# A change to a kernel

A Trainium2 kernel in raw Bass for eight cores. Each change is traced through the code before it is run; then its result is given, and at the end why.

## The inputs

From the reference program:

~~~python
kernel_name = 'mk_seq_preln_d1_jaxref_2048_12f9f8'
def setup_inputs(seed: int = 0):
    np.random.seed(seed)
    _w = jnp.asarray
    def _L0_attn_setup():
        import jax, jax.numpy as jnp
        import numpy as np
        D_MODEL = 2048
        NUM_HEADS = 32
        NUM_KV_HEADS = 8
        HEAD_DIM = D_MODEL // NUM_HEADS
        KV_DIM = NUM_KV_HEADS * HEAD_DIM
        key = jax.random.key(seed)
        ks = jax.random.split(key, 9)
        s = 1.0 / np.sqrt(D_MODEL)
        x = jax.random.normal(ks[0], (4, 1024, D_MODEL), dtype=jnp.float32)
        Wq = jax.random.uniform(ks[1], (D_MODEL, D_MODEL), jnp.float32, -s, s)
        bq = jax.random.uniform(ks[2], (D_MODEL,), jnp.float32, -s, s)
        Wk = jax.random.uniform(ks[3], (D_MODEL, KV_DIM), jnp.float32, -s, s)
        bk = jax.random.uniform(ks[4], (KV_DIM,), jnp.float32, -s, s)
        Wv = jax.random.uniform(ks[5], (D_MODEL, KV_DIM), jnp.float32, -s, s)
        bv = jax.random.uniform(ks[6], (KV_DIM,), jnp.float32, -s, s)
        Wo = jax.random.uniform(ks[7], (D_MODEL, D_MODEL), jnp.float32, -s, s)
        bo = jax.random.uniform(ks[8], (D_MODEL,), jnp.float32, -s, s)
        return {'x': x, 'Wq': Wq, 'bq': bq, 'Wk': Wk, 'bk': bk, 'Wv': Wv, 'bv': bv, 'Wo': Wo, 'bo': bo}
    _L0_attn_in = _L0_attn_setup()
    def _L0_ffn_setup():
        import jax, jax.numpy as jnp
        import numpy as np
        ZERO_POINT = 128.0
        def _dequant(wq, scale):
            return (wq.astype(jnp.float32) - ZERO_POINT) * scale[:, None]
        key = jax.random.key(seed)
        ks = jax.random.split(key, 7)
        H, I = (2048, 8192)
        B, S = (2, 2048)
        hidden_state = jax.random.normal(ks[0], (B, S, H), dtype=jnp.float32)
        gate_w = jax.random.randint(ks[1], (I, H), 0, 256, dtype=jnp.int32)
        up_w = jax.random.randint(ks[2], (I, H), 0, 256, dtype=jnp.int32)
        down_w = jax.random.randint(ks[3], (H, I), 0, 256, dtype=jnp.int32)
        gate_scale = jax.random.uniform(ks[4], (I,), dtype=jnp.float32) * 0.02
        up_scale = jax.random.uniform(ks[5], (I,), dtype=jnp.float32) * 0.02
        down_scale = jax.random.uniform(ks[6], (H,), dtype=jnp.float32) * 0.02
        return {'hidden_state': hidden_state, 'gate_w': gate_w, 'gate_scale': gate_scale, 'up_w': up_w, 'up_scale': up_scale, 'down_w': down_w, 'down_scale': down_scale}
    _L0_ffn_in = _L0_ffn_setup()
    _d = {
        "L0_attn_x": _L0_attn_in["x"],
        "L0_attn_Wq": _L0_attn_in["Wq"],
        "L0_attn_bq": _L0_attn_in["bq"],
        "L0_attn_Wk": _L0_attn_in["Wk"],
        "L0_attn_bk": _L0_attn_in["bk"],
        "L0_attn_Wv": _L0_attn_in["Wv"],
        "L0_attn_bv": _L0_attn_in["bv"],
        "L0_attn_Wo": _L0_attn_in["Wo"],
        "L0_attn_bo": _L0_attn_in["bo"],
        "L0_ffn_gate_w": _L0_ffn_in["gate_w"],
        "L0_ffn_gate_scale": _L0_ffn_in["gate_scale"],
        "L0_ffn_up_w": _L0_ffn_in["up_w"],
        "L0_ffn_up_scale": _L0_ffn_in["up_scale"],
        "L0_ffn_down_w": _L0_ffn_in["down_w"],
        "L0_ffn_down_scale": _L0_ffn_in["down_scale"],
    }
    _x0 = _d["L0_attn_x"]
    _d["L0_attn_x"] = jax.random.normal(jax.random.fold_in(jax.random.key(seed), 1), (4, 2048, 2048), dtype=_x0.dtype)
    del _x0
    return _d
~~~

## The kernel

This version passes the check below. Parts that the changes do not touch are left out, as marked.

~~~python
import numpy as np
import ml_dtypes
import concourse.bass as bass
import concourse.mybir as mybir
from concourse.bass_utils import run_bass_kernel_spmd
from contextlib import ExitStack
F32 = mybir.dt.float32
BF16 = mybir.dt.bfloat16
I32 = mybir.dt.int32
U8 = mybir.dt.uint8
AF = mybir.ActivationFunctionType
ALU = mybir.AluOpType
AX = mybir.AxisListType
P = 128
D = 2048
S = 2048
TOK = 1024
KVD = 512
NH, NKV, HD = 32, 8, 64
II = 8192
EPS = 1e-5
KB = 1024
ARENA_BYTES = 203 * KB
def _pair_of_head(h):
    j2, r = divmod(h, 8)
    if r < 4:
        return 4 * j2 + r, 0
    return 4 * j2 + (r - 4), 64
def _heads_of_pair(pj):
    j2, i = divmod(pj, 4)
    return 8 * j2 + i, 8 * j2 + 4 + i
def build_program():
    nc = bass.Bass("TRN2", target_bir_lowering=False)
    xt = nc.dram_tensor("xt", [S, D], F32, kind="ExternalInput")
    wq = nc.dram_tensor("wq", [16, P, D], F32, kind="ExternalInput")
    wk = nc.dram_tensor("wk", [P, II], F32, kind="ExternalInput")
    wv = nc.dram_tensor("wv", [P, II], F32, kind="ExternalInput")
    wo = nc.dram_tensor("wo", [4, P, II], F32, kind="ExternalInput")
    bq2 = nc.dram_tensor("bq2", [P, 16], F32, kind="ExternalInput")
    bk2 = nc.dram_tensor("bk2", [P, 4], F32, kind="ExternalInput")
    bvb = nc.dram_tensor("bvb", [P, KVD], F32, kind="ExternalInput")
    bob = nc.dram_tensor("bob", [P, D], F32, kind="ExternalInput")
    gwt = nc.dram_tensor("gwt", [32, P, 4096], I32, kind="ExternalInput")
    uwt = nc.dram_tensor("uwt", [32, P, 4096], I32, kind="ExternalInput")
    dwt = nc.dram_tensor("dwt", [4, 8, P, 4096], I32, kind="ExternalInput")
    gs2 = nc.dram_tensor("gs2", [P, 64], F32, kind="ExternalInput")
    us2 = nc.dram_tensor("us2", [P, 64], F32, kind="ExternalInput")
    dsb_d = nc.dram_tensor("dsb", [P, D], F32, kind="ExternalInput")
    ident_d = nc.dram_tensor("ident", [P, P], BF16, kind="ExternalInput")
    out_d = nc.dram_tensor("out", [TOK, D], F32, kind="ExternalOutput")
    x2d = nc.dram_tensor("x2d", [TOK, D], F32, kind="Internal")
    hmd = nc.dram_tensor("hmd", [12, P, D], BF16, kind="Internal")
    with ExitStack() as ctx:
        def sbuf(name, shape, dtype):
            return ctx.enter_context(nc.sbuf_tensor(name, shape, dtype))
        def psum(name, shape, dtype):
            return ctx.enter_context(nc.psum_tensor(name, shape, dtype))
        arena = sbuf("arena", [P, ARENA_BYTES], U8)
        vb = arena.bitcast(BF16)
        vf = arena.bitcast(F32)
        def bfv(off, cols):
            return vb[:, off // 2: off // 2 + cols]
        def f32v(off, cols):
            return vf[:, off // 4: off // 4 + cols]
# ... lines 65 to 73 left out
        PS_A = psum("PS_A", [P, 1024], F32)
        PS_B = psum("PS_B", [P, 1024], F32)
        PS_C = psum("PS_C", [P, 1024], F32)
        PS_D = psum("PS_D", [P, 1024], F32)
        PS_TR = PS_D.bitcast(BF16)
        SEM = {}
        for _s in (["XDC", "XDI", "BOB", "WK", "WV"]
# ... lines 81 to 90 left out
            SEM[_s] = ctx.enter_context(nc.semaphore(_s))
        PE = SEM["PE"]
        ACT = SEM["ACT"]
        DVE = SEM["DVE"]
        GP = SEM["GP"]
        EL = {"t": [], "v": [], "s": [], "y": [], "g": []}
        C = dict(pe=0, act=0, dve=0, gp=0)
        DC = {k: 0 for k in SEM}
        def y_dma(sname, out, in_):
            s = SEM[sname]
            EL["y"].append(lambda e, o=out, i=in_:
                           e.dma_start(o, i).then_inc(s, 16))
            DC[sname] += 16
            return DC[sname]
        def g_dma(sname, out, in_):
            s = SEM[sname]
            EL["g"].append(lambda e, o=out, i=in_:
                           e.dma_start(o, i).then_inc(s, 16))
            DC[sname] += 16
            return DC[sname]
        def _wait(lst, sem, val):
            if val > 0:
                if isinstance(sem, str):
                    sem = SEM[sem]
                lst.append(lambda e, s=sem, v=val: e.wait_ge(s, v))
        def t_wait(sem, val):
            _wait(EL["t"], sem, val)
        def v_wait(sem, val):
            _wait(EL["v"], sem, val)
        def s_wait(sem, val):
            _wait(EL["s"], sem, val)
        def y_wait(sem, val):
            _wait(EL["y"], sem, val)
        def g_wait(sem, val):
            _wait(EL["g"], sem, val)
        def mm(out, l, r, start, stop, inc=False, skip=False):
            if inc:
                C['pe'] += 1
                EL["t"].append(lambda e, o=out, ll=l, rr=r, a=start, b=stop, k=skip:
                               e.matmul(o, ll, rr, start=a, stop=b,
                                        skip_group_check=k).then_inc(PE, 1))
            else:
                EL["t"].append(lambda e, o=out, ll=l, rr=r, a=start, b=stop, k=skip:
                               e.matmul(o, ll, rr, start=a, stop=b,
                                        skip_group_check=k))
            return C['pe']
        def t_trans(out, in_, inc=False):
            if inc:
                C['pe'] += 1
                EL["t"].append(lambda e, o=out, i=in_:
                               e.transpose(o, i, identb[:]).then_inc(PE, 1))
            else:
                EL["t"].append(lambda e, o=out, i=in_:
                               e.transpose(o, i, identb[:]))
            return C['pe']
# ... lines 146 to 158 left out
        def v_op(name, *args, inc=False, chain=False):
            if chain:
                v_wait(DVE, C['dve'])
            if inc:
                C['dve'] += 1
                EL["v"].append(lambda e, n=name, a=args:
                               getattr(e, n)(*a).then_inc(DVE, 1))
            else:
                EL["v"].append(lambda e, n=name, a=args: getattr(e, n)(*a))
            return C['dve']
        def g_op(name, *args):
            C['gp'] += 1
            EL["g"].append(lambda e, n=name, a=args:
                           getattr(e, n)(*a).then_inc(GP, 1))
            return C['gp']
        HT_KB = {0: 82, 1: 0, 2: 66, 3: 130}
        def HT(b, c):
            return bfv((HT_KB[b] + c) * KB, 512)
        def HT_all(b):
            return bfv(HT_KB[b] * KB, 16 * 512).rearrange("p (c n) -> p c n", c=16)
        def KT(j2):
            return bfv((16 + 4 * j2) * KB, 2048)
        def V128(t):
            return bfv((32 + 2 * t) * KB, 1024)
        def CTXT(qh, dc):
            return bfv((66 + 16 * qh + dc) * KB, 512)
        WK = bfv(98 * KB, II)
        WV = bfv(114 * KB, II)
        def WQ(i):
            return bfv((130 + 4 * (i % 4)) * KB, D)
        XT_KB = [146, 154, 170, 178]
        def XT(g):
            return f32v(XT_KB[g % 4] * KB, D)
        def HB(g):
            return bfv((186 + 4 * (g % 3)) * KB, D)
        def PT(n):
            return bfv((146 + 2 * (n % 8)) * KB, 1024)
        def QT(grp, i):
            return bfv((162 + 4 * (grp % 2) + i) * KB, 512)
        def CTU(u):
            return f32v((170 + 4 * (u % 2)) * KB, 1024)
        REC = f32v(178 * KB, 1024)
        BOB = f32v(182 * KB, D)
        def XC(w):
            return f32v((190 + 2 * (w % 4)) * KB, 512)
        def half(ps, i):
            return ps[:, (i % 2) * 512:(i % 2) * 512 + 512]
# ... lines 206 to 210 left out
        ORDER = [8, 9, 10, 11, 12, 13, 14, 15, 0, 1, 2, 3, 4, 5, 6, 7]
        xd_x, dve_mv, act_r, dve_n, pe_tr = {}, {}, {}, {}, {}
        ev0, ev1, pe_v, dve_v1, pe_k, act_k = {}, {}, {}, {}, {}, {}
        xd_consts = [0]
        def ld_x(g):
            y_wait(DVE, dve_n.get(g - 4, 0))
            xd_x[g] = ("XD%d" % (g % 4), y_dma(
                "XD%d" % (g % 4), XT(g), xt[ORDER[g] * P:(ORDER[g] + 1) * P, :]))
            if g == 2:
                y_dma("XDC", bvbb[:], bvb[:])
            if g == 3:
                y_dma("XDC", bk2b[:], bk2[:])
                y_dma("XDC", bq2b[:], bq2[:])
                y_dma("XDC", gs2b[:], gs2[:])
                xd_consts[0] = y_dma("XDC", us2b[:], us2[:])
        def rstd(k):
            s_wait(DVE, dve_mv[k])
            s_act(mv[k % 8][:, 2:3], mv[k % 8][:, 1:2], AF.Ln,
                  bias=epsb[:], inc=True)
            act_r[k] = s_act(mv[k % 8][:, 3:4], mv[k % 8][:, 2:3], AF.Exp,
                             scale=-0.5, inc=True, chain=True)
        def normalise(k, dst, src):
            v_wait(ACT, act_r[k])
            dve_n[k] = v_op("tensor_scalar", dst, src, mv[k % 8][:, 0:1],
                            mv[k % 8][:, 3:4], ALU.subtract, ALU.mult, inc=True)
        def stats1(g):
            v_wait(*xd_x[g])
            for c in range(4):
                v_op("bn_stats", bns[g % 8][:, c * 6:(c + 1) * 6],
                     XT(g)[:, c * 512:(c + 1) * 512], inc=True)
            dve_mv[g] = v_op("bn_aggr", mv[g % 8][:, 0:2], bns[g % 8][:],
                             inc=True, chain=True)
            rstd(g)
        def norm1(g):
            v_wait(PE, pe_tr.get((g - 3, 1), 0))
            normalise(g, HB(g), XT(g))
        def tr1(g):
            if g == 0:
                t_wait("XDI", xd_ident)
            t_wait(DVE, dve_n[g])
            for h in range(2):
                if g:
                    t_wait(*((DVE, ev0[g - 1]), (ACT, ev1[g - 1]))[h])
                for c in range(8):
                    c8 = h * 8 + c
                    t_trans(PS_TR[:, h * 1024 + c * P:h * 1024 + (c + 1) * P],
                            HB(g)[:, c8 * P:(c8 + 1) * P], inc=(c == 7))
                pe_tr[(g, h)] = C['pe']
        def trdst(g, h):
            b, bt = divmod(ORDER[g], 4)
            return (HT_all(b)[:, h * 8:(h + 1) * 8, bt * P:(bt + 1) * P],
                    PS_TR[:, h * 1024:(h + 1) * 1024]
                    .rearrange("p (c n) -> p c n", c=8))
        def trev(g):
            v_wait(PE, pe_tr[(g, 0)])
            ev0[g] = v_op("tensor_copy", *trdst(g, 0), inc=True)
            s_wait(PE, pe_tr[(g, 1)])
            ev1[g] = s_act(*trdst(g, 1), AF.Copy, inc=True)
        def vproj(g):
            b, bt = divmod(ORDER[g], 4)
            if g == 0:
                t_wait("WV", wd_wv)
            t_wait(DVE, max(ev0[g], dve_v1.get(g - 2, 0)))
            t_wait(ACT, ev1[g])
            for c in range(16):
                mm(half(PS_A, g), HT(b, c)[:, bt * P:(bt + 1) * P],
                   WV[:, c * 512:(c + 1) * 512], start=(c == 0), stop=(c == 15),
                   inc=(c == 15))
            pe_v[g] = C['pe']
        def vev(g):
            if g == 0:
                v_wait("XDC", xd_consts[0])
            v_wait(PE, pe_v[g])
            dve_v1[g] = v_op(
                "tensor_add",
                V128(ORDER[g]).rearrange("p (k n) -> p k n", k=8)[:, :, 0:64],
                half(PS_A, g).rearrange("p (k n) -> p k n", k=8),
                bvbb.rearrange("p (k n) -> p k n", k=8), inc=True)
        def kproj(i):
            b, m = ORDER[4 * (i // 4)] // 4, i % 4
            if i == 0:
                t_wait("WK", wd_wk)
                s_wait("XDC", xd_consts[0])
            g = 4 * (i // 4) + 3
            t_wait(DVE, ev0[g])
            t_wait(ACT, max(ev1[g], act_k.get(i - 2, 0)))
            for c in range(16):
                mm(half(PS_B, i), WK[:, c * 512 + m * P:c * 512 + (m + 1) * P],
                   HT(b, c), start=(c == 0), stop=(c == 15), inc=(c == 15))
            pe_k[i] = C['pe']
        def kev(i):
            b, m = ORDER[4 * (i // 4)] // 4, i % 4
            s_wait(PE, pe_k[i])
            act_k[i] = s_act(KT(m)[:, b * 512:(b + 1) * 512], half(PS_B, i),
                             AF.Identity, bias=bk2b[:, m:m + 1], inc=True)
        QLOC = [0, 2, 1, 3]
        wd_wq, pe_q, dve_q = {}, {}, {}
        def qmi(k):
            return 4 * ((k // 4) % 4) + QLOC[k % 4]
        def ld_wq(k):
            wd_wq[k] = ("WQ%d" % (k % 4),
                        g_dma("WQ%d" % (k % 4), WQ(k), wq[qmi(k), :, :]))
        def q_mm(k, c, ps):
            mm(ps, WQ(k)[:, c * P:(c + 1) * P], HT(k // 16, c),
               start=(c == 0), stop=(c == 15), inc=(c == 15))
            pe_q[k] = C['pe']
        def q_ev(k, ps):
            v_wait(PE, pe_q[k])
            for hh in range(2):
                pj, base = _pair_of_head(2 * qmi(k) + hh)
                dve_q[k] = v_op(
                    "tensor_scalar_add", QT(k // 4, pj % 4)[base:base + 64, :],
                    ps[hh * 64:(hh + 1) * 64, :],
                    bq2b[hh * 64:(hh + 1) * 64, qmi(k):qmi(k) + 1], inc=(hh == 1))
# ... lines 325 to 377 left out
        def ld_wo(i, n, kb):
            wd_wo[i] = ("WO%d" % (i % 4), g_dma("WO%d" % (i % 4),
                                                bfv(kb * KB, II), wo[n, :, :]))
        units = [(qh, pj) for qh in range(2) for pj in range(16)]
        act_e, pe_s, pe_x, dve_ct, dve_nm = {}, {}, {}, {}, {}
        XSCHED = {4: [0], 5: [1, 2], 6: [3], 7: [4, 5]}
        for s_ in range(8, 18):
            XSCHED[s_] = [s_ - 2]
        def scores(n):
            u, kc = divmod(n, 16)
            qh, pj = units[u]
            j2, i = divmod(pj, 4)
            grp = u // 4
            ps = (PS_A, PS_B)[n % 2]
            if n == 0:
                t_wait(DVE, dve_0)
                t_wait(ACT, act_0)
            t_wait(ACT, act_e.get(n - 2, 0))
            if kc == 0 and i == 0 and grp:
                t_wait(DVE, dve_q[4 * grp + 3])
            mm(ps[:, 0:512], KT(j2)[0:64, kc * P:(kc + 1) * P],
               QT(grp, i)[0:64, :], start=True, stop=True)
            mm(ps[:, 512:1024], KT(j2)[64:128, kc * P:(kc + 1) * P],
               QT(grp, i)[64:128, :], start=True, stop=True, inc=True)
            pe_s[n] = C['pe']
            if n == 0:
                s_wait(DVE, dve_0)
            s_wait(PE, pe_s[n])
            act_e[n] = s_act(PT(n), ps[:], AF.Exp, scale=0.125, inc=True)
        def context(u, kc):
            j2 = units[u][1] // 4
            n = 16 * u + kc
            if n == 0:
                t_wait(GP, gp_ones)
            t_wait(ACT, act_e[n])
            if kc == 0:
                t_wait(DVE, dve_ct.get(u - 1, 0))
            for hh in range(2):
                mm(PS_C[:, hh * 512:(hh + 1) * 512],
                   V128(kc)[:, (2 * j2 + hh) * P:(2 * j2 + hh + 1) * P],
                   PT(n)[:, hh * 512:(hh + 1) * 512],
                   start=(kc == 0), stop=(kc == 15), inc=(hh == 1))
            pe_x[n] = C['pe']
        def divide(u):
            qh, pj = units[u]
            v_wait(PE, pe_x[16 * u + 15])
            v_wait(DVE, dve_nm.get(u - 2, 0))
            dve_ct[u] = v_op("tensor_copy", CTU(u), PS_C[:], inc=True)
            v_wait(DVE, max(dve_ct[u], dve_nm.get(u - 1, 0)))
            for hh in range(2):
                cs = slice(hh * 512, hh * 512 + 512)
                r = v_op("reciprocal", REC[0:64, cs], CTU(u)[64:128, cs], inc=True)
            for hh, h in enumerate(_heads_of_pair(pj)):
                cs = slice(hh * 512, hh * 512 + 512)
                b = (h % 2) * 64
                if hh == 0:
                    v_wait(DVE, r)
                dve_nm[u] = v_op("tensor_mul", CTXT(qh, h // 2)[b:b + 64, :],
                                 CTU(u)[0:64, cs], REC[0:64, cs], inc=True)
        fill_free = {}
        fill_n = [0]
        xd_xc, gp_xc, xd_x2c, pe_w, dve_w2, dve_bn = {}, {}, {}, {}, {}, {}
        def fill_bank():
            k = fill_n[0]
            fill_n[0] += 1
            if k >= 2:
                t_wait(DVE, fill_free[k - 2])
            return k, half(PS_D, k)
        def q_tile(k):
            f, ps = fill_bank()
            t_wait(*wd_wq[k])
            for c in range(16):
                q_mm(k, c, ps)
                if c == 15:
                    q_ev(k, ps)
                    fill_free[f] = dve_q[k]
                    if k + 4 < 32:
                        g_wait(PE, pe_q[k])
                        ld_wq(k + 4)
                    elif k == 31:
                        g_wait(PE, pe_q[k])
                        ld_wo(4, 0, 0)
                        ld_wo(5, 1, 130)
                yield
        def ld_xc(w):
            if w >= 4:
                y_wait("X2C%d" % (w % 4), xd_x2c[w - 4])
            n, tm = divmod(w, 4)
            xd_xc[w] = ("XC%d" % (w % 4), y_dma(
                "XC%d" % (w % 4), XC(w),
                xt[tm * P:(tm + 1) * P, n * 512:(n + 1) * 512]))
        def bo_xc(w):
            g_wait(*xd_xc[w])
            if w == 0:
                g_wait("BOB", xd_bob)
            n = w // 4
            gp_xc[w] = g_op("tensor_tensor", XC(w), XC(w),
                            BOB[:, n * 512:(n + 1) * 512], ALU.add)
        WO_KB = {0: 98, 1: 114, 2: 98, 3: 114}
        def w_tile(w):
            n, tm = divmod(w, 4)
            f, ps = fill_bank()
            bo_xc(w)
            t_wait(*wd_wo[n])
            t_wait(DVE, dve_nm[15])
            for dc in range(16):
                mm(ps, CTXT(0, dc)[:, tm * P:(tm + 1) * P],
                   bfv(WO_KB[n] * KB, II)[:, dc * 512:(dc + 1) * 512],
                   start=(dc == 0), stop=(dc == 15), inc=(dc == 15))
                if dc == 15:
                    pe_w[w] = C['pe']
                    v_wait(PE, pe_w[w])
                    v_wait(GP, gp_xc[w])
                    dve_w2[w] = v_op("tensor_tensor", XC(w), ps, XC(w), ALU.add,
                                     inc=True)
                    fill_free[f] = dve_w2[w]
                    v_wait(DVE, dve_w2[w])
                    dve_bn[w] = v_op("bn_stats", bns[tm][:, n * 6:(n + 1) * 6],
                                     XC(w), inc=True)
                    y_wait(DVE, dve_bn[w])
                    xd_x2c[w] = y_dma(
                        "X2C%d" % tm, x2d[tm * P:(tm + 1) * P,
                                          n * 512:(n + 1) * 512], XC(w))
                    if w + 4 < 16:
                        ld_xc(w + 4)
                    if w in (3, 7):
                        g_wait(PE, pe_w[w])
                        ld_wo(2 + w // 4, 2 + w // 4, WO_KB[2 + w // 4])
                yield
        def filler():
            for k in range(4, 20):
                yield from q_tile(k)
            k, w = 20, 0
            for pat in ("QQWQQWW", "QWQWQWQ", "QWQWQWQ", "WWWWWWW"):
                for c in pat:
                    if c == "Q":
                        yield from q_tile(k)
                        k += 1
                    else:
                        yield from w_tile(w)
                        w += 1
        F0 = [1, 1, 3, 2, 1, 0, 1, 0, 1, 1, 1, 1, 1, 1, 1, 0]
        F1 = [2, 1, 4, 4, 2, 0, 2, 0, 2, 2, 1, 2, 2, 1, 2, 1]
        FU0 = [0] * 8 + [2] * 8
        g_wait(PE, pe_0)
        ld_wo(0, 0, 98)
        ld_wo(1, 1, 114)
        fill = filler()
        for n in range(514):
            u, s = divmod(n, 16)
            if n < 512:
                scores(n)
            for uu, ss in ((u - 1, s + 16), (u, s)):
                if 0 <= uu < 32:
                    for kc in XSCHED.get(ss, ()):
                        context(uu, kc)
                        if kc == 15:
                            divide(uu)
            if n < 512:
                for _ in range((FU0 if u == 0 else F0 if u < 16 else F1)[s]):
                    next(fill)
            if n == 16 * 16:
                y_wait(PE, pe_0)
                for w in range(4):
                    ld_xc(w)
        for _ in fill:
            raise AssertionError
        def blk(kb, cols=512):
            return bfv(kb * KB, cols)
        SEQ = [0, 1, 4, 2, 5, 3, 6, 7]
        XR_KB = {0: 16, 1: 24, 4: 32, 2: 40, 5: 170, 3: 16, 6: 24, 7: 16}
        XR_PREV = {3: 0, 6: 1, 7: 3}
        def XR(tm):
            return f32v(XR_KB[tm] * KB, D)
        def HB2(tm):
            return bfv((198, 146)[SEQ.index(tm) % 2] * KB, D)
        XS_KB = {4: 32, 3: 40, 6: 48, 7: 56, 1: 150}
        def XS(j):
            return bfv(XS_KB[j] * KB, 4096)
        RAW_KB = [190, 98, 106, 114]
        def RAW(i):
            return bfv(RAW_KB[i % 4] * KB, 4096)
        SUM_KB = [158, 122]
        SUM_IDX = {5: 0, 1: 1, 2: 2, 7: 3, 6: 4}
        def SUM(i, j):
            return bfv((SUM_KB[i % 2] + 2 * SUM_IDX[j]) * KB, 1024)
        def WT(s):
            return f32v((132 + 4 * s) * KB, 512)
        def VT(s):
            return f32v((134 + 4 * s) * KB, 512)
        GS_IDX = {11: 0, 12: 1, 21: 2, 22: 3}
        def GSL(j):
            return bfv((140 + GS_IDX[j]) * KB, 512)
        PSALL = [PS_A, PS_B, PS_C, PS_D]
        def BK(i):
            return PSALL[i // 2][:, (i % 2) * 512:(i % 2) * 512 + 512]
        H2_KB = {(0, 0): 66, (1, 0): 74, (0, 1): 82, (1, 1): 90}
        def B_(hh, th):
            return bfv(H2_KB[(hh, th)] * KB, 4096).rearrange("p (c n) -> p c n", c=8)
        def xsv(j):
            return XS(j).rearrange("p (c n) -> p c n", c=8)
        hm_free = ([0 + 4 * i for i in range(8)] + [170 + 4 * i for i in range(5)])
        hm_home = {}
        for p_ in range(12):
            hm_home[p_] = [hm_free[p_] + b for b in range(4)]
        later = ([kb + b for kb in hm_free for b in range(4)]
                 + list(range(144, 150)) + [64, 65] + list(range(198, 203))
                 + list(range(74, 90)))
        late_first = later[48:] + later[:48]
        for p_ in range(12, 32):
            hm_home[p_] = late_first[4 * (p_ - 12):4 * (p_ - 12) + 4]
        reload_kb = [32 + 4 * i for i in range(8)] + [150 + 4 * i for i in range(4)]
        def HM(p, isub, th):
            return blk(hm_home[p][isub * 2 + th])
        raw_dma, pe_m, act_cen, dve_sum = {}, {}, {}, {}
        def load_raw(i):
            if i < 64:
                src = (gwt if i % 2 == 0 else uwt)[i // 2, :, :]
            else:
                src = dwt[(i - 64) // 8, DGRP[(i - 64) % 8], :, :]
            raw_dma[i] = ("RW%d" % (i % 4), g_dma("RW%d" % (i % 4), RAW(i), src))
        DGRP = [3, 4, 5, 6, 7, 0, 1, 2]
        def center(i, q):
            if q == 0:
                s_wait(*raw_dma[i])
            v = RAW(i)[:, q * 1024:(q + 1) * 1024]
            act_cen[i] = s_act(v, v, AF.Copy, bias=-128.0, inc=True)
        SUMS = {5: (0, 1, "add"), 1: (0, 3, "add"), 2: (2, 3, "add"),
                7: (1, 3, "subtract"), 6: (2, 0, "subtract")}
        def wsum(i, j):
            qa, qb, op = SUMS[j]
            v_wait(ACT, act_cen[i])
            v_wait(PE, pe_m.get((i - 2, j), 0))
            r = RAW(i)
            dve_sum[(i, j)] = v_op(
                "tensor_tensor", SUM(i, j), r[:, qa * 1024:(qa + 1) * 1024],
                r[:, qb * 1024:(qb + 1) * 1024], ALU_OF[op], inc=True)
        ALU_OF = {"add": ALU.add, "subtract": ALU.subtract}
        xd_xr, pe_wo, dve_x2, gp_xr, xd_x2o = {}, {}, {}, {}, {}
        pe_t2, act_t2, dve_xs = {}, {}, {}
        PS3 = [PS_A, PS_B, PS_C]
        WO2 = [bfv(kb * KB, II) for kb in (0, 130, 98, 114)]
        XRS = {16: 0, 24: 1, 32: 2, 40: 3, 170: 4}
        def n2(tm):
            return 16 + tm
        def ld_xr(tm):
            s = XRS[XR_KB[tm]]
            if tm == 0:
                y_wait(PE, pe_s[447])
            if tm == 1:
                y_wait(PE, pe_s[511])
            if tm in (4, 2):
                y_wait(PE, pe_x[511])
            if tm == 5:
                y_wait(DVE, dve_nm[31])
            if tm in XR_PREV:
                y_wait(DVE, dve_n[n2(XR_PREV[tm])])
            if tm < 4:
                y_wait("X2C%d" % tm, xd_x2c[12 + tm])
                src = x2d
            else:
                src = xt
            xd_xr[tm] = ("XR%d" % s, y_dma("XR%d" % s, XR(tm),
                                           src[tm * P:(tm + 1) * P, :]))
            if tm >= 4:
                g_wait(*xd_xr[tm])
                gp_xr[tm] = g_op("tensor_tensor", XR(tm), XR(tm), BOB, ALU.add)
        def wo_mm(tm, h, dcs):
            for dc in dcs:
                if tm == 4 and h == 0:
                    t_wait(DVE, dve_nm[31 if dc in (13, 15) else 30])
                for n in range(2):
                    mm(PS3[(2 * (tm - 4) + h) % 3][:, n * 512:n * 512 + 512],
                       CTXT(1, dc)[:, (tm - 4) * P:(tm - 3) * P],
                       WO2[2 * h + n][:, dc * 512:(dc + 1) * 512],
                       start=(dc == 0), stop=(dc == 15), inc=(dc == 15 and n == 1))
            pe_wo[(tm, h)] = C['pe']
        DC4 = [d for d in range(16) if d not in (13, 15)]
        def wo_tile(tm):
            if tm == 4:
                t_wait(ACT, act_e[511])
                t_wait(*wd_wo[4])
                t_wait(*wd_wo[5])
                wo_mm(4, 0, DC4)
                t_wait(*wd_wo[3])
                wo_mm(4, 1, DC4)
                wo_mm(4, 0, (13, 15))
                wo_mm(4, 1, (13, 15))
                return
            for h in range(2):
                idx = 2 * (tm - 4) + h
                t_wait(DVE, dve_ct[31] if idx == 2 else
                       dve_x2[(4 + (idx - 3) // 2, (idx - 3) % 2)])
                wo_mm(tm, h, range(16))
        def x2_tile(tm):
            for h in range(2):
                ps = PS3[(2 * (tm - 4) + h) % 3]
                v_wait(PE, pe_wo[(tm, h)])
                v_wait(GP, gp_xr[tm])
                sl = slice(h * 1024, h * 1024 + 1024)
                dve_x2[(tm, h)] = v_op("tensor_tensor", XR(tm)[:, sl], ps[:],
                                       XR(tm)[:, sl], ALU.add, inc=True)
                v_wait(DVE, dve_x2[(tm, h)])
                for c in (2 * h, 2 * h + 1):
                    bn = v_op("bn_stats", bns[tm][:, c * 6:(c + 1) * 6],
                              XR(tm)[:, c * 512:(c + 1) * 512], inc=True)
            y_wait(DVE, dve_x2[(tm, 1)])
            s = XRS[XR_KB[tm]]
            xd_x2o[tm] = y_dma("X2O%d" % s, x2d[tm * P:(tm + 1) * P, :], XR(tm))
            return bn
        def aggr2(tm, bn):
            v_wait(DVE, bn)
            dve_mv[n2(tm)] = v_op("bn_aggr", mv[tm][:, 0:2], bns[tm][:], inc=True)
            rstd(n2(tm))
        def norm2(tm):
            i = SEQ.index(tm)
            if tm < 4:
                v_wait(*xd_xr[tm])
            if i >= 2:
                v_wait(PE, pe_t2[(SEQ[i - 2], 1)])
            normalise(n2(tm), HB2(tm), XR(tm))
        def tr2(tm):
            i = SEQ.index(tm)
            t_wait(DVE, dve_n[n2(tm)])
            for h in range(2):
                if i:
                    t_wait(ACT, act_t2[(SEQ[i - 1], h)])
                else:
                    t_wait(DVE, max(fill_free.values()))
                for c in range(8):
                    c8 = h * 8 + c
                    t_trans(PS_TR[:, h * 1024 + c * P:h * 1024 + (c + 1) * P],
                            HB2(tm)[:, c8 * P:(c8 + 1) * P], inc=(c == 7))
                pe_t2[(tm, h)] = C['pe']
                s_wait(PE, pe_t2[(tm, h)])
                act_t2[(tm, h)] = s_act(
                    B_(h, tm // 4)[:, :, (tm % 4) * P:(tm % 4 + 1) * P],
                    PS_TR[:, h * 1024:(h + 1) * 1024]
                    .rearrange("p (c n) -> p c n", c=8), AF.Copy, inc=True)
        def xs_cols(tm):
            c = slice((tm - 4) * P, (tm - 3) * P)
            v_wait(ACT, act_t2[(tm, 1)] if tm < 7 else ev7["s"])
            for j, x, y, op in ((1, B_(0, 0), B_(1, 1), ALU.add),
                                (3, B_(0, 1), B_(1, 1), ALU.subtract),
                                (7, B_(1, 0), B_(1, 1), ALU.add),
                                (6, B_(0, 0), B_(0, 1), ALU.add)):
                dve_xs[j] = v_op("tensor_tensor", xsv(j)[:, :, c],
                                 x[:, :, c], y[:, :, c], op, inc=True)
        def tile7():
            for c in range(4):
                ps = PS3[(6 + c // 2) % 3][:, (c % 2) * 512:(c % 2) * 512 + 512]
                if c % 2 == 0:
                    t_wait(DVE, dve_x2[(5, 1) if c == 0 else (6, 0)])
                for dc in range(16):
                    mm(ps, CTXT(1, dc)[:, 384:512],
                       WO2[c][:, dc * 512:(dc + 1) * 512],
                       start=(dc == 0), stop=(dc == 15), inc=(dc == 15))
                v_wait(PE, C['pe'])
                v_wait(GP, gp_xr[7])
                v = XR(7)[:, c * 512:(c + 1) * 512]
                x2 = v_op("tensor_tensor", v, ps, v, ALU.add, inc=True)
                v_wait(DVE, x2)
                bn = v_op("bn_stats", bns[7][:, c * 6:(c + 1) * 6], v, inc=True)
                if c == 1:
                    fill_gap()
            pe_wo[(7, 1)] = C['pe']
            dve_x2[(7, 1)] = x2
            aggr2(7, bn)
            y_wait(DVE, x2)
            s_ = XRS[XR_KB[7]]
            xd_x2o[7] = y_dma("X2O%d" % s_, x2d[7 * P:8 * P, :], XR(7))
        def fill_gap():
            xs_cols(5)
            v_wait(ACT, act_t2[(3, 1)])
            dve_xs[4] = v_op("tensor_tensor", xsv(4), B_(1, 0), B_(0, 0),
                             ALU.subtract, inc=True)
        def norm7():
            v_wait(ACT, act_r[n2(7)])
            v_wait(PE, pe_t2[(6 - 1, 1)])
            n = {}
            for h in (1, 0):
                sl = slice(h * 1024, h * 1024 + 1024)
                n[h] = v_op("tensor_scalar", HB2(7)[:, sl], XR(7)[:, sl],
                            mv[7][:, 0:1], mv[7][:, 3:4], ALU.subtract, ALU.mult,
                            inc=True)
            for h in (1, 0):
                t_wait(DVE, n[h])
                t_wait(ACT, act_t2[(6, h)])
                for c in range(8):
                    c8 = h * 8 + c
                    t_trans(PS_TR[:, h * 1024 + c * P:h * 1024 + (c + 1) * P],
                            HB2(7)[:, c8 * P:(c8 + 1) * P], inc=(c == 7))
                pe_t2[(7, h)] = C['pe']
                dst = B_(h, 1)[:, :, 384:512]
                src = PS_TR[:, h * 1024:(h + 1) * 1024] \
                    .rearrange("p (c n) -> p c n", c=8)
                if h == 1:
                    v_wait(PE, pe_t2[(7, h)])
                    ev7["v"] = v_op("tensor_copy", dst, src, inc=True)
                else:
                    s_wait(PE, pe_t2[(7, h)])
                    ev7["s"] = s_act(dst, src, AF.Copy, inc=True)
        ev7 = {}
        for tm in (0, 1, 4, 2, 5):
            ld_xr(tm)
        for tm in range(4):
            aggr2(tm, dve_bn[12 + tm])
        norm2(0)
        ld_xr(3)
        norm2(1)
        ld_xr(6)
        wo_tile(4)
        tr2(0)
        tr2(1)
        for i in range(4):
            g_wait("X2C%d" % i, xd_x2c[12 + i])
        g_wait(PE, pe_wo[(4, 1)])
        load_raw(0)
        aggr2(4, x2_tile(4))
        norm2(2)
        norm2(4)
        wo_tile(5)
        tr2(4)
        tr2(2)
        aggr2(5, x2_tile(5))
        norm2(3)
        ld_xr(7)
        norm2(5)
        xs_cols(4)
        wo_tile(6)
        tr2(5)
        tr2(3)
        aggr2(6, x2_tile(6))
        norm2(6)
        for q in range(4):
            center(0, q)
        tile7()
        tr2(6)
        g_wait(PE, pe_wo[(7, 1)])
        for i in range(1, 4):
            load_raw(i)
        t_wait(ACT, act_cen[0])
        t_wait(DVE, max(dve_xs[4], dve_x2[(6, 1)]))
        B11 = [blk(66 + c) for c in range(8)]
        B22 = [blk(90 + c) for c in range(8)]
        def xop(j):
            if j == 2:
                return B11
            if j == 5:
                return B22
            return [XS(j)[:, c * 512:(c + 1) * 512] for c in range(8)]
        def wop(u, j):
            if j == 3:
                src = RAW(u)[:, 0:1024]
            elif j == 4:
                src = RAW(u)[:, 3072:4096]
            else:
                src = SUM(u, j)
            return [src[:, c * P:(c + 1) * P] for c in range(8)]
        xops = {j: xop(j) for j in range(1, 8)}
        act_s5, act_g, dve_w, dve_v, dve_v2 = {}, {}, {}, {}, {}
        dve_t11, dve_t22, dve_hm = {}, {}, {}
        xd_hsp, xd_hrl = {}, {}
        def product(u, j, bank, first, last):
            w = wop(u, j)
            for c in range(8):
                mm(BK(bank), w[c], xops[j][c], start=(first and c == 0),
                   stop=(c == 7), inc=(c == 7), skip=not first)
            pe_m[(u, j)] = C['pe']
        def gu_unit(u):
            p, up = divmod(u, 2)
            ba, bd, be = 3 * up, 3 * up + 1, 3 * up + 2
            W, V = WT(up), VT(up)
            def sums(j):
                if u + 1 < 64:
                    wsum(u + 1, j)
            def cen(q):
                center(u + 2, q)
            def hmid(pos, isub, th, src, ready):
                v_wait(ACT, act_g[(p, pos)])
                if pos == 12 and p == 0:
                    for tm in (4, 5, 6, 7):
                        v_wait("X2O%d" % XRS[XR_KB[tm]], xd_x2o[tm])
                    v_wait(GP, gp_xr[7])
                if pos == 12 and p in hm_war:
                    v_wait("HSP", hm_war[p])
                dve_hm[(p, pos)] = v_op(
                    "scalar_tensor_tensor", HM(p, isub, th), src,
                    us2b[:, 2 * p + isub:2 * p + isub + 1], GSL(pos),
                    ALU.mult, ALU.mult, inc=True)
            def gate(pos, isub, src):
                if p > 0:
                    s_wait(DVE, dve_hm[(p - 1, pos)])
                act_g[(p, pos)] = s_act(
                    GSL(pos), src, AF.Silu,
                    scale=gs2b[:, 2 * p + isub:2 * p + isub + 1], inc=True)
            if u == 0:
                product(0, 4, bd, True, False)
                norm7()
                xs_cols(6)
                v_wait(DVE, ev7["v"])
                xs_cols(7)
                for j in (5, 1, 2, 7, 6):
                    wsum(0, j)
                t_wait(DVE, ev7["v"])
            t_wait(DVE, max(dve_sum[(u, 5)], dve_t22.get(u - 2, 0)))
            product(u, 5, be, True, False)
            s_wait(PE, pe_m[(u, 5)])
            if u >= 2:
                if up:
                    s_wait(DVE, dve_hm[(p - 1, 11)])
                else:
                    s_wait(DVE, dve_t11[u - 2])
            act_s5[u] = s_act(W, BK(be), AF.Copy, inc=True)
            if u == 0:
                for q in range(4):
                    center(1, q)
            t_wait(ACT, act_cen[u])
            t_wait(DVE, dve_v2.get(u - 2, 0))
            if u:
                product(u, 4, bd, True, False)
            v_wait(ACT, act_s5[u])
            v_wait(PE, pe_m[(u, 4)])
            dve_w[u] = v_op("tensor_tensor", W, BK(bd), W, ALU.subtract, inc=True)
            sums(5)
            cen(0)
            cen(1)
            t_wait(DVE, max(dve_sum[(u, 1)], dve_t11.get(u - 2, 0), dve_xs[1]))
            product(u, 1, ba, True, False)
            v_wait(PE, pe_m[(u, 1)])
            v_wait(DVE, dve_w[u])
            if u >= 2 and not up:
                v_wait(ACT, act_g[(p - 1, 22)])
            dve_v[u] = v_op("tensor_tensor", V, BK(ba), W, ALU.add, inc=True)
            sums(1)
            t_wait(ACT, act_s5[u])
            product(u, 3, be, False, False)
            if up:
                v_wait(PE, pe_m[(u, 3)])
                hmid(12, 0, 1, BK(be), None)
            else:
                s_wait(PE, pe_m[(u, 3)])
                gate(12, 0, BK(be))
            sums(2)
            cen(2)
            t_wait(DVE, max(dve_w[u], dve_sum[(u, 2)]))
            product(u, 2, bd, False, True)
            if up:
                v_wait(PE, pe_m[(u, 2)])
                hmid(21, 1, 0, BK(bd), None)
            else:
                s_wait(PE, pe_m[(u, 2)])
                gate(21, 1, BK(bd))
                v_wait(ACT, act_g[(p, 21)])
            v_wait(DVE, dve_v[u])
            dve_v2[u] = v_op("tensor_tensor", V, V, BK(bd), ALU.subtract, inc=True)
            sums(7)
            cen(3)
            t_wait(DVE, max(dve_v[u], dve_sum[(u, 7)]))
            product(u, 7, ba, False, True)
            v_wait(PE, pe_m[(u, 7)])
            dve_t11[u] = v_op("tensor_tensor", W, BK(ba), W, ALU.add, inc=True)
            sums(6)
            if up:
                v_wait(DVE, dve_t11[u])
                hmid(11, 0, 0, W, None)
            else:
                s_wait(DVE, dve_t11[u])
                gate(11, 0, W)
            t_wait(DVE, dve_sum[(u, 6)])
            if up:
                t_wait(DVE, dve_hm[(p, 12)])
            else:
                t_wait(ACT, act_g[(p, 12)])
            product(u, 6, be, False, True)
            v_wait(PE, pe_m[(u, 6)])
            v_wait(DVE, dve_v2[u])
            dve_t22[u] = v_op("tensor_tensor", V, V, BK(be), ALU.add, inc=True)
            if up:
                v_wait(DVE, dve_t22[u])
                hmid(22, 1, 1, V, None)
            else:
                s_wait(DVE, dve_t22[u])
                gate(22, 1, V)
            if u + 4 < 96:
                g_wait(PE, pe_m[(u, 3)])
                g_wait(DVE, dve_sum[(u, 6)])
                load_raw(u + 4)
            if up and p < 12:
                y_wait(DVE, dve_hm[(p, 22)])
                y_wait(DVE, dve_hm[(p, 11)])
                xd_hsp[p] = y_dma("HSP", hmd[p, :, :], blk(hm_home[p][0], 2048))
        hm_war = {}
        for p in range(32):
            if p == 12:
                for p_ in range(12, 32):
                    hm_war[p_] = xd_hsp[11]
            gu_unit(2 * p)
            gu_unit(2 * p + 1)
        DSBv = f32v(122 * KB, D)
        y_wait(PE, pe_m[(63, 6)])
        xd_dsb = y_dma("DSB", DSBv, dsb_d[:])
        y_wait("HSP", xd_hsp[11])
        for p in range(12):
            xd_hrl[p // 4] = y_dma("HRL%d" % (p // 4), blk(reload_kb[p], 2048),
                                   hmd[p, :, :])
            hm_home[p] = [reload_kb[p] + b for b in range(4)]
        def X2P(tm):
            return f32v(((66 if tm < 4 else 82) + 2 * tm) * KB, 512)
        def TD(i):
            return f32v((132 + 2 * (i % 2)) * KB, 512)
        xd_xp, xd_op, dve_ev, pe_dn = {}, {}, {}, {}
        def ld_x2(q, tm):
            if q == 0:
                if tm == 0:
                    y_wait(PE, pe_m[(63, 2)])
            else:
                y_wait("OP%d" % tm, xd_op[(q - 1, tm)])
            xd_xp[(q, tm)] = y_dma(
                "XP%d" % tm, X2P(tm),
                x2d[tm * P:(tm + 1) * P, q * 512:(q + 1) * 512])
        for tm in range(8):
            ld_x2(0, tm)
        for c in range(32):
            q, cc = divmod(c, 8)
            grp = DGRP[cc]
            i = 64 + c
            t_wait(ACT, act_cen[i])
            if q == 0 and cc >= 5:
                t_wait("HRL%d" % (cc - 5), xd_hrl[cc - 5])
            if q == 0 and cc < 5:
                t_wait(DVE, dve_hm[(4 * grp + 3, 22)])
            for tm in range(8):
                if cc == 0:
                    if q == 0:
                        t_wait(DVE, dve_t22[62 if tm < 3 else 63])
                    else:
                        t_wait(DVE, dve_ev[(q - 1, tm)])
                for k in range(8):
                    pr, isub = 4 * grp + k // 2, k % 2
                    mm(BK(tm), HM(pr, isub, tm // 4)[:, (tm % 4) * P:
                                                     (tm % 4 + 1) * P],
                       RAW(i)[:, k * 512:(k + 1) * 512],
                       start=(cc == 0 and k == 0), stop=(cc == 7 and k == 7),
                       inc=(k == 7))
                if cc == 7:
                    v_wait(PE, C['pe'])
                    if q == 0 and tm == 0:
                        v_wait("DSB", xd_dsb)
                    n = 8 * q + tm
                    v_op("tensor_tensor", TD(n), BK(tm),
                         DSBv[:, q * 512:(q + 1) * 512], ALU.mult, inc=True)
                    v_wait("XP%d" % tm, xd_xp[(q, tm)])
                    v = X2P(tm)
                    dve_ev[(q, tm)] = v_op(
                        "tensor_tensor", v, v, TD(n), ALU.add,
                        inc=True, chain=True)
                    y_wait(DVE, dve_ev[(q, tm)])
                    xd_op[(q, tm)] = y_dma(
                        "OP%d" % tm,
                        out_d[tm * P:(tm + 1) * P, q * 512:(q + 1) * 512], v)
            pe_dn[c] = C['pe']
            if c + 4 < 32:
                g_wait(PE, pe_dn[c])
                load_raw(i + 4)
            if c + 2 < 32:
                for k in range(4):
                    center(i + 2, k)
            if cc == 7 and q < 3:
                for tm in range(8):
                    ld_x2(q + 1, tm)
        for tm in range(8):
            y_wait("OP%d" % tm, xd_op[(3, tm)])
        return _finish(nc, EL)
def _finish(nc, EL):
    with nc.Block() as block:
        @block.tensor
        def _(eng):
            for f in EL["t"]:
                f(eng)
        @block.vector
        def _(eng):
            for f in EL["v"]:
                f(eng)
        @block.scalar
        def _(eng):
            for f in EL["s"]:
                f(eng)
        @block.sync
        def _(eng):
            for f in EL["y"]:
                f(eng)
        @block.gpsimd
        def _(eng):
            for f in EL["g"]:
                f(eng)
    return nc
_cache = {}
def _get_program():
    if "p" not in _cache:
        _cache["p"] = build_program()
    return _cache["p"]
# ... lines 1080 to 1127 left out
def kernel(**inputs):
    nc = _get_program()
    in_maps = make_in_maps(inputs)
    res = run_bass_kernel_spmd(nc, in_maps, core_ids=list(range(8)))
    out = np.empty((4, S, D), np.float32)
    for c in range(8):
        b, half = divmod(c, 2)
        out[b, half * TOK:(half + 1) * TOK] = res.results[c]["out"]
    return out
~~~

## The check

Each version is built for the chip and then run in the instruction-level simulator with its race detector on. The run must end, and the outputs must be finite and agree with the reference within bounds. A version can fail by a data race, a semaphore race, a deadlock, NaN or inf, wrong values, a read of memory that it has not written, or a refusal by the build. The simulator fills memory that was never written with NaN and refuses most reads of bytes that still belong to an earlier tile.

## Change 1, to the kernel above

~~~diff
--- before.py
+++ after.py
@@ -545,7 +545,7 @@
         def blk(kb, cols=512):
             return bfv(kb * KB, cols)
         SEQ = [0, 1, 4, 2, 5, 3, 6, 7]
-        XR_KB = {0: 16, 1: 24, 4: 32, 2: 40, 5: 170, 3: 16, 6: 24, 7: 16}
+        XR_KB = {0: 16, 1: 24, 4: 56, 2: 40, 5: 170, 3: 16, 6: 24, 7: 16}
         XR_PREV = {3: 0, 6: 1, 7: 3}
         def XR(tm):
             return f32v(XR_KB[tm] * KB, D)
@@ -617,7 +617,7 @@
         pe_t2, act_t2, dve_xs = {}, {}, {}
         PS3 = [PS_A, PS_B, PS_C]
         WO2 = [bfv(kb * KB, II) for kb in (0, 130, 98, 114)]
-        XRS = {16: 0, 24: 1, 32: 2, 40: 3, 170: 4}
+        XRS = {16: 0, 24: 1, 56: 2, 40: 3, 170: 4}
         def n2(tm):
             return 16 + tm
         def ld_xr(tm):
@@ -717,6 +717,9 @@
         def xs_cols(tm):
             c = slice((tm - 4) * P, (tm - 3) * P)
             v_wait(ACT, act_t2[(tm, 1)] if tm < 7 else ev7["s"])
+            if tm == 4:
+                v_wait(DVE, dve_n[n2(4)])
+                v_wait("X2O2", xd_x2o[4])
             for j, x, y, op in ((1, B_(0, 0), B_(1, 1), ALU.add),
                                 (3, B_(0, 1), B_(1, 1), ALU.subtract),
                                 (7, B_(1, 0), B_(1, 1), ALU.add),
@@ -738,18 +741,24 @@
                 x2 = v_op("tensor_tensor", v, ps, v, ALU.add, inc=True)
                 v_wait(DVE, x2)
                 bn = v_op("bn_stats", bns[7][:, c * 6:(c + 1) * 6], v, inc=True)
+                dve_x2[(7, c // 2)] = x2
                 if c == 1:
-                    fill_gap()
+                    xs4_cols(3)
+                    wsum(0, 5)
+                    tr2(6)
+                if c == 2:
+                    xs_cols(6)
             pe_wo[(7, 1)] = C['pe']
-            dve_x2[(7, 1)] = x2
             aggr2(7, bn)
+            wsum(0, 1)
             y_wait(DVE, x2)
             s_ = XRS[XR_KB[7]]
             xd_x2o[7] = y_dma("X2O%d" % s_, x2d[7 * P:8 * P, :], XR(7))
-        def fill_gap():
-            xs_cols(5)
-            v_wait(ACT, act_t2[(3, 1)])
-            dve_xs[4] = v_op("tensor_tensor", xsv(4), B_(1, 0), B_(0, 0),
+        def xs4_cols(tm):
+            c = slice(tm * P, (tm + 1) * P)
+            v_wait(ACT, act_t2[(tm, 1)])
+            dve_xs[4] = v_op("tensor_tensor", xsv(4)[:, :, c],
+                             B_(1, 0)[:, :, c], B_(0, 0)[:, :, c],
                              ALU.subtract, inc=True)
         def norm7():
             v_wait(ACT, act_r[n2(7)])
@@ -796,6 +805,8 @@
         aggr2(4, x2_tile(4))
         norm2(2)
         norm2(4)
+        xs4_cols(0)
+        xs4_cols(1)
         wo_tile(5)
         tr2(4)
         tr2(2)
@@ -804,20 +815,21 @@
         ld_xr(7)
         norm2(5)
         xs_cols(4)
+        xs4_cols(2)
         wo_tile(6)
         tr2(5)
         tr2(3)
         aggr2(6, x2_tile(6))
+        xs_cols(5)
         norm2(6)
         for q in range(4):
             center(0, q)
         tile7()
-        tr2(6)
         g_wait(PE, pe_wo[(7, 1)])
         for i in range(1, 4):
             load_raw(i)
         t_wait(ACT, act_cen[0])
-        t_wait(DVE, max(dve_xs[4], dve_x2[(6, 1)]))
+        t_wait(DVE, dve_x2[(7, 0)])
         B11 = [blk(66 + c) for c in range(8)]
         B22 = [blk(90 + c) for c in range(8)]
         def xop(j):
@@ -840,6 +852,8 @@
         xd_hsp, xd_hrl = {}, {}
         def product(u, j, bank, first, last):
             w = wop(u, j)
+            if u == 0 and j in dve_xs:
+                t_wait(DVE, dve_xs[j])
             for c in range(8):
                 mm(BK(bank), w[c], xops[j][c], start=(first and c == 0),
                    stop=(c == 7), inc=(c == 7), skip=not first)
@@ -874,10 +888,9 @@
             if u == 0:
                 product(0, 4, bd, True, False)
                 norm7()
-                xs_cols(6)
                 v_wait(DVE, ev7["v"])
                 xs_cols(7)
-                for j in (5, 1, 2, 7, 6):
+                for j in (2, 7, 6):
                     wsum(0, j)
                 t_wait(DVE, ev7["v"])
             t_wait(DVE, max(dve_sum[(u, 5)], dve_t22.get(u - 2, 0)))
@@ -902,7 +915,7 @@
             sums(5)
             cen(0)
             cen(1)
-            t_wait(DVE, max(dve_sum[(u, 1)], dve_t11.get(u - 2, 0), dve_xs[1]))
+            t_wait(DVE, max(dve_sum[(u, 1)], dve_t11.get(u - 2, 0)))
             product(u, 1, ba, True, False)
             v_wait(PE, pe_m[(u, 1)])
             v_wait(DVE, dve_w[u])
~~~

### Trace

1. Hunks in order.
- `XR_KB[4]` goes from 32 to 56 KB, so XR(4) is bytes 56-64 KB.
- `XRS` is rekeyed 32→56, with slot number 2 kept (semaphores XR2, X2O2).
- `xs_cols(4)` gains waits on `dve_n[20]` and on X2O2.
- `tile7` sets `dve_x2[(7, c // 2)]`. At c==1 it runs `xs4_cols(3)`, `wsum(0, 5)` and `tr2(6)`; at c==2 it runs `xs_cols(6)`. `wsum(0, 1)` follows `aggr2(7)`.
- `fill_gap` becomes `xs4_cols(tm)`, one 128-column block of XS(4) at 32-40 KB.
- The driver calls `xs4_cols(0)`, `(1)` and `(2)`, moves `xs_cols(5)` before `norm2(6)`, drops the late `tr2(6)`, and waits on `dve_x2[(7, 0)]`.
- `product` waits on `dve_xs[j]` for u=0. The late `xs_cols(6)` and wsums 5 and 1 go. The j=1 wait loses `dve_xs[1]`.

2. XR(4) at 56-64 KB. The earlier owner is V128(12..15) at 56, 58, 60 and 62 KB, read by `context`. `ld_xr(4)` has `if tm in (4, 2): y_wait(PE, pe_x[511])`, the last context matmul. XR(0) and XR(1) are at 16-32, XR(2) at 40-48, XR(5) at 170-178. There is no overlap with these. `XRS[56]` is 2, so XR2 and X2O2 keep one use each. The semaphore list is partly left out, but the names do not change.

3. Does XS(7), now over XR(4), get written too early? Its first writer is `xs_cols(4)`. The last readers of XR(4) are `bn_stats`, `norm2(4)` and the store to x2d. `v_wait(DVE, dve_n[n2(4)])` covers the Vector readers and `v_wait("X2O2", xd_x2o[4])` covers the store with its full count of 16. `xd_x2o[4]` is set by `x2_tile(4)`, traced earlier. Can that wait block for ever? The store sits in the sync queue behind `ld_xr(3)` (needs `dve_n[16]`) and `ld_xr(6)` (needs `dve_n[17]`), then needs `dve_x2[(4,1)]`. All three are before `xs_cols(4)` on the Vector queue. No cycle.

4. XS(4) at 32-40 KB, written early by `xs4_cols(0)`. The old bytes are V128(0..3). The wait is `act_t2[(0,1)]`; that evacuation waits for `pe_t2[(0,1)]`, and the PE issued it after context 511. The Trainium skill's TensorE page says matmuls complete in program order. Closed. Nothing loads into 32-40 any more. The hm homes start as 0-32 and 170-190, and 32-64 is reloaded only in the down phase.

5. Are all four column blocks of XS(4) produced from finished sources? Sources are B_(1,0) and B_(0,0), columns tm*128..+128.
- tm=0 and 1: `tr2(0)`, `tr2(1)` are traced before.
- tm=2: `tr2(2)` is traced before `xs_cols(4)`.
- tm=3: `tr2(3)` is traced before `tile7`.
Each call waits for `act_t2[(tm,1)]`, which follows h=0 on the strict FIFO ACT queue. Columns 0..511 are full. The key `dve_xs[4]` holds the last count.

6. Circular waits at the new Vector positions. `xs4_cols(1)` waits for evacuation (1,1). Its transposes need only `dve_n[17]` and evacuation 0, and ACT reaches it before rstd(21) and later work. `xs_cols(5)` waits for `act_t2[(5,1)]`: the PE passes `wo_tile(6)` (needs `dve_x2[(4,1)]` and `(5,0)`) and `tr2(5)` (needs `dve_n[21]`, `act_t2[(2,1)]`). All of these are earlier Vector work, except `act_t2[(2,1)]`, an ACT evacuation that itself rests on earlier Vector work. `norm2(6)` then needs rstd(22), which is behind `tr2(3)` on ACT and needs `dve_n[19]`, also earlier.

7. `tile7`, c==1. Vector: x2, bn_stats, XS(4) block 3, then `wsum(0,5)` waiting for `act_cen[0]`. ACT order is evacuations 5 and 3, rstd(22), center(0,0..3), evacuation 6, rstd(23). Center needs `raw_dma[0]`, issued by gpsimd after `pe_wo[(4,1)]`. No center waits on later Vector work. PE: c=0 and c=1 matmuls, then `tr2(6)` needing `dve_n[22]` (Vector, before tile7) and `act_t2[(3,h)]`, then c=2. At c==2 the Vector waits for evacuation (6,1), whose transposes precede the c=2 matmuls. It progresses.

8. Does the early `tr2(6)` overwrite live context data? B_(h,1) is 82-98 KB, the same bytes as CTXT(1, dc). Evacuation 6 writes columns 256:384 of each 1 KB row. `tile7` still reads `CTXT(1, dc)[:, 384:512]` only, and `wo_tile(6)`, the reader of 256:384, is earlier on the PE than the transposes the evacuation waits for. Disjoint bytes. HB2(6) at 198 KB is next written by nobody in tile7; HB2(7) is at 146. PS_TR is PS_D, one 2 KB bank per h, and tile7 uses PS_A and PS_B.

9. `pe_wo[(7,1)] = C['pe']` is still taken after c=3, and each `v_wait(PE, C['pe'])` comes right after its mm, before `tr2(6)` counts. So the loads into 98-122 KB stay behind all readers of WO2.

10. SUM(0,5) at 158-160 and SUM(0,1) at 160-162 KB are written earlier now. The old bytes are PT(6) and PT(7), last read by context. The Vector is past waits on `pe_wo[(7,·)]`-range counts. XS(1) ends at 158. Closed. RAW(0) quarters are centred, because `act_cen[0]` is the fourth count.

11. The first product: `product(0, 4, bd)`, bd=1, the upper half of PS_A. It was last filled by tile7 c=1. `dve_x2[(7, 0)]` is set at c=0 and overwritten at c=1, so the wait is the c=1 evacuation. It also exceeds `dve_x2[(6,1)]`. XS(4) is covered by `if u == 0 and j in dve_xs: t_wait(DVE, dve_xs[j])`. The weights come from the retained `t_wait(ACT, act_cen[0])`.

12. Could product(0,5) now start too early, since `dve_sum[(0,5)]` has dropped to a tile7 value? Bank 2 is lower PS_B, read by x2 at c==2, and B22 needs tile 7's h=1 columns. The retained `t_wait(DVE, ev7["v"])` stands in front and is later than both. Tiles 4-6 of B22 are covered by `t_wait(ACT, act_t2[(6, h)])` in norm7.

13. product(0,1): the removed `dve_xs[1]` returns inside `product`, by then the value from `xs_cols(7)`. j=3, 7 and 6 get the same. `xs_cols(6)` combines blocks of tiles 2 and 6, both evacuated; `xs_cols(7)` waits for `ev7["s"]`, and the explicit `ev7["v"]` wait precedes it. wsum 2, 7 and 6 remain in the list, so all five sums exist exactly once.

14. norm7 writes HB2(7) at 146, last used by tile 3. Its wait names pe_t2(5,1) only, but the Vector has already waited for tile7's matmuls, after `tr2(3)` on the PE. norm7's `act_t2[(6, h)]` is still defined, because `tr2(6)` ran in tile7. Operands are two bf16 SBUF inputs starting at partition 0, which is legal on VectorE.

15. Weighing: no unordered access, missing value or cycle turned up. The riskiest new access is XS(7) over XR(4) while its store may be in flight; `v_wait("X2O2", xd_x2o[4])` closes it. Next is the bank-1 reuse, closed by `t_wait(DVE, dve_x2[(7, 0)])`. The forecast is that the version passes.

Verdict before the run: it passes the check (chance of passing: 91 in 100).

### Result

The version passed the check. It also gave the right result on a Trainium2 chip.

## Why change 1 passed

A near version failed with a data race:

~~~text
RaceCondition: Single-core race (core 0)
READ(arena) without proper synchronization with prior op WRITE(arena) which is DVE instruction #449, but this READ is only synchronized with DVE instructions through #448.
Prior Instruction I-12450 : DVE TensorTensor out=[dt.bfloat16@arena_set+20864:[[103936, 128], [512, 8], [1, 128]]] in=[dt.bfloat16@arena_set+42368:[[103936, 128], [512, 8], [1, 128]], dt.bfloat16@arena_set+46464:[[103936, 128], [512, 8], [1, 128]]] op=AluOpType.subtract  update:S[DVE]++1
[cut]
~~~

From that version to this one:

~~~diff
--- before.py
+++ after.py
@@ -742,4 +742,5 @@
                 v_wait(DVE, x2)
                 bn = v_op("bn_stats", bns[7][:, c * 6:(c + 1) * 6], v, inc=True)
+                dve_x2[(7, c // 2)] = x2
                 if c == 1:
                     xs4_cols(3)
@@ -749,5 +750,4 @@
                     xs_cols(6)
             pe_wo[(7, 1)] = C['pe']
-            dve_x2[(7, 1)] = x2
             aggr2(7, bn)
             wsum(0, 1)
@@ -830,5 +830,5 @@
             load_raw(i)
         t_wait(ACT, act_cen[0])
-        t_wait(DVE, max(dve_xs[4], dve_x2[(6, 1)]))
+        t_wait(DVE, dve_x2[(7, 0)])
         B11 = [blk(66 + c) for c in range(8)]
         B22 = [blk(90 + c) for c in range(8)]
@@ -853,4 +853,6 @@
         def product(u, j, bank, first, last):
             w = wop(u, j)
+            if u == 0 and j in dve_xs:
+                t_wait(DVE, dve_xs[j])
             for c in range(8):
                 mm(BK(bank), w[c], xops[j][c], start=(first and c == 0),
@@ -914,5 +916,5 @@
             cen(0)
             cen(1)
-            t_wait(DVE, max(dve_sum[(u, 1)], dve_t11.get(u - 2, 0), dve_xs[1]))
+            t_wait(DVE, max(dve_sum[(u, 1)], dve_t11.get(u - 2, 0)))
             product(u, 1, ba, True, False)
             v_wait(PE, pe_m[(u, 1)])
~~~

The weakest place is `product(0, 3, ...)`, which reads XS(3), last written by `xs_cols(7)`. In the kernel before the change, `wsum(0, 5)` and `wsum(0, 1)` ran after `xs_cols(7)`, so the PE's waits on `dve_sum[(u, 5)]` before product 5 and on `dve_sum[(u, 1)]` before product 1 also covered XS(3). The change moves both sums into `tile7`, before `xs_cols(7)`, and that cover is lost. In the passing version, `if u == 0 and j in dve_xs: t_wait(DVE, dve_xs[j])` restores it operand by operand.

The near version had only `dve_xs[1]` in the wait before product 1. Its message fits this. The write is a bf16 subtract at element 20864, or 40.75 KB: XS(3) at 40 KB plus column 384, tile 7's block. Its inputs, 42368 and 46464, are 82.75 and 90.75 KB, B_(0,1) and B_(1,1). That is the j=3 instruction, #449. The j=1 write just before it is #448, exactly how far the reader was synchronized. The reader is not named in the part of the message shown; in the code the only reader of XS(3) that comes before the wait on `dve_sum[(u, 2)]` is product 3 on the PE.

The deciding rule comes from the message and the code: a reader must be behind a wait that covers the DVE count of the last write to its own operand, be it for that count or a later one. Products 7 and 6 were already covered by the wait on `dve_sum[(u, 2)]`, because `wsum(0, 2)` still follows `xs_cols(7)`.

The trace in hindsight. The forecast was right, and step 13 decided it: it found that `product` now waits for each operand's `dve_xs[j]`, with the value from `xs_cols(7)`. It did not spell out that moving `wsum(0, 5)` and `wsum(0, 1)` removed XS(3)'s former cover, and step 15 ranked XS(7) over XR(4) and the bank reuse above it. The near version's run shows XS(3) was the fragile operand. Step 2 noted the semaphore list as partly left out; the pass settles that XR2 and X2O2 exist. The pass also settles the doubts about cycles in steps 3, 6 and 7.

To carry over. When a write is moved earlier in an engine's queue, list every later reader that relied on its count to cover other writes as well, and check that each operand's own last write is still waited for.
